# A change to a kernel

A Trainium2 kernel in raw Bass. Each change is traced through the code before it is run; then its result is given, and at the end why.

## The inputs

The reference program's inputs, by name, type and shape:

~~~text
L0_attn_X: float32 [4, 1024, 128]
L0_attn_Wq: float32 [128, 128]
L0_attn_bq: float32 [128]
L0_attn_Wk: float32 [128, 128]
L0_attn_bk: float32 [128]
L0_attn_Wv: float32 [128, 128]
L0_attn_bv: float32 [128]
L0_attn_Wo: float32 [128, 128]
L0_attn_bo: float32 [128]
L0_ffn_Wqkv: float32 [6, 128, 3072]
L0_ffn_q_scale: float32 [6, 64]
L0_ffn_k_scale: float32 [6, 64]
L0_ffn_Wo: float32 [6, 1024, 128]
L0_ffn_ln_g: float32 [6, 128]
L0_ffn_ln_b: float32 [6, 128]
L0_ffn_W1: float32 [6, 128, 682]
L0_ffn_b1: float32 [6, 682]
L0_ffn_W2: float32 [6, 341, 128]
L0_ffn_b2: float32 [6, 128]
L0_c: float32 [4, 128]
L0_wmod: float32 [128, 768]
~~~

## The kernel

This version passes the check below. Parts that the changes do not touch are left out, as marked.

~~~python
from contextlib import ExitStack
import numpy as np
import concourse.bass as bass
from concourse import mybir
F32 = mybir.dt.float32
BF16 = mybir.dt.bfloat16
ALU = mybir.AluOpType
ACT = mybir.ActivationFunctionType
AX = mybir.AxisListType
P = 128
B, S, D = 4, 1024, 128
NT = S // P
H, DH = 16, 8
NL = 6
LH, LD = 16, 64
INNER = LH * LD
WIN = 32
FF = int(D * 4 * 2 / 3)
LN_EPS = 1e-5
MASKED = -1e30
QB = 64
KB = QB + WIN
CH = [(c * P, min(P, FF - c * P)) for c in range((FF + P - 1) // P)]
NPART = 3
NPROD = NPART * NPART * DH
MROW = 96
KROWS = MROW + 2
GH = 4
NG = B * H // GH
VW = 32
class Count:
    def __init__(self, sem, per=1):
        self.sem, self.per = sem, per
    def at(self, n, k=None):
        k = self.per if k is None else k
        if isinstance(n, tuple):
            base, off = n
            return base * self.per + (self.per * off + k)
        return self.per * n + k
    def wait(self, engine, n, k=None):
        engine.wait_ge(self.sem, self.at(n, k))
def build(nc, ins, out):
    pe, act, dve, pool, sp = nc.tensor, nc.scalar, nc.vector, nc.gpsimd, nc.sync
    whole = ExitStack()
    def sb(ctx, name, shape, dt=F32):
        return ctx.enter_context(nc.sbuf_tensor(name, shape, dt))
    def ps(ctx, name, shape, dt=F32):
        return ctx.enter_context(nc.psum_tensor(name, shape, dt))
    def count(ctx, name, per=1):
        return Count(ctx.enter_context(nc.semaphore(name)), per)
    X = sb(whole, "X", [P, B, NT, D])
    ident = sb(whole, "ident", [P, P])
    ident_b = sb(whole, "ident_b", [P, P], BF16)
# ... lines 54 to 60 left out
    first = ExitStack()
# ... lines 62 to 66 left out
    with ExitStack() as c:
# ... lines 68 to 83 left out
        for dst, src in ((cT[:, :], ins["cT"]), (wmod[:, :], ins["wmod"]), (X[:, :, :, :], x_dram),
                         (woT[:, :], ins["woT"]), (rows[:, 0, :], ins["bv"]), (rows[:, 1, :], ins["bo"])):
            sp.dma_start(dst, src).then_inc(s_in.sem, 16)
# ... lines 87 to 93 left out
        act.activation(sig[:, 0, :], cT[:, :], ACT.Exp, scale=-1.0).then_inc(s_e.sem, 1)
        n_v = 0
        def step(ins_):
            nonlocal n_v
            n_v += 1
            ins_.then_inc(s_v.sem, 1)
            dve.wait_ge(s_v.sem, n_v)
# ... lines 101 to 105 left out
        step(dve.tensor_tensor(out=sig[:, 0, :], in0=cT[:, :], in1=sig[:, 2, :], op=ALU.mult))
        pe.wait_ge(s_v.sem, n_v)
        pe.wait_ge(s_in.sem, 16 * 6)
        for j in range(6):
            mm = pe.matmul(p_mod[:, j, :], wmod[:, j * D:(j + 1) * D], sig[:, 0, :], start=True, stop=True)
        mm.then_inc(s_m.sem, 1)
# ... lines 112 to 116 left out
        step(dve.tensor_tensor(out=tmp[:, 0, :, :], in0=gates, in1=tmp[:, 0, :, :], op=ALU.max))
# ... lines 118 to 120 left out
        step(dve.tensor_tensor(out=gates, in0=tmp[:, 0, :, :], in1=tmp[:, 1, :, :], op=ALU.mult))
        for j in range(6):
# ... lines 123 to 128 left out
            act.activation(mod[:, j, :, :], p_bc[:, j, :, :], ACT.Copy).then_inc(s_mc.sem, 1)
        dve.wait_ge(s_mc.sem, 6)
        dve.tensor_copy(gate_b[:, :, :], mod[:, 5, :, :])
        nc.all_engine_barrier()
    CT = 4
    NC = B * NT // CT
    with ExitStack() as c:
        wT = [sb(c, f"w{n}T", [P, D]) for n in "qkv"]
        bias = sb(c, "bias_qk", [P, 2])
        stats = sb(c, "stats", [P, 2, CT, 6])
        mv = sb(c, "mv", [P, 2, CT, 2])
        power = sb(c, "power", [P, CT])
# ... lines 141 to 149 left out
        s_w = count(c, "s_w", 16)
# ... lines 151 to 161 left out
        for dst, src in ((wT[0][:, :], ins["wqT"]), (wT[1][:, :], ins["wkT"]), (wT[2][:, :], ins["wvT"]),
                         (bias[:, 0:1], ins["bq"]), (bias[:, 1:2], ins["bk"])):
            sp.dma_start(dst, src).then_inc(s_w.sem, 16)
        pool.memset(power[:, :], -0.5).then_inc(s_pw.sem, 1)
        pool.wait_ge(s_pw.sem, 1)
        pe.wait_ge(s_w.sem, 16 * 5)
        act.wait_ge(s_w.sem, 16 * 5)
# ... lines 169 to 194 left out
        def chunk(n, b, u, fresh):
# ... lines 196 to 199 left out
            for j in range(CT):
                mm = pe.transpose(p_t[:, u, j * P:(j + 1) * P], hn[:, u, j, :], ident[:, :])
            mm.then_inc(s_t.sem, 1)
# ... lines 203 to 205 left out
            act.activation(hT[:, u, :], p_t[:, u, :], ACT.Copy).then_inc(s_hT.sem, 1)
# ... lines 207 to 213 left out
            for j in range(CT):
                pe.matmul(p_v[:, u, j, :], hT[:, u, j * P:(j + 1) * P], wT[2][:, :], start=True, stop=False)
                mm = pe.matmul(p_v[:, u, j, :], ones[0:1, :], rows[:, 0, :], start=False, stop=True)
            mm.then_inc(s_vp.sem, 1)
            for i in range(2):
# ... lines 219 to 221 left out
                act.activation(full[:, u, i, :], p_qk[:, u, i, :], ACT.Identity,
                               bias=bias[:, i:i + 1]).then_inc(s_full.sem, 1)
            s_vp.wait(act, n)
            act.activation(VA[:, b, CT * u:CT * u + CT, :, 0:DH],
                           p_v[:, u, :, :].rearrange("p t (h d) -> p t h d", d=DH),
                           ACT.Copy).then_inc(s_va.sem, 1)
            for i in range(2):
# ... lines 229 to 234 left out
                dve.tensor_tensor(out=rest[:, i, :], in0=full[:, u, i, :], in1=parts[:, u, i, 0, :],
                                  op=ALU.subtract).then_inc(s_sp.sem, 1)
# ... lines 237 to 239 left out
                dve.tensor_tensor(out=parts[:, u, i, 2, :], in0=rest[:, i, :], in1=parts[:, u, i, 1, :],
                                  op=ALU.subtract).then_inc(s_sp.sem, 2)
                s_sp.wait(sp, n, k + 5)
# ... lines 243 to 249 left out
        for u in range(2):
            for i in range(2):
                s_pd[u][i].wait(sp, B - 1)
        nc.all_engine_barrier()
    with ExitStack() as c:
        QA = sb(c, "QA", [KROWS, 2, 2, GH, 512], BF16)
        KA = sb(c, "KA", [KROWS, 2, GH, S], BF16)
        VG = sb(c, "VG", [P, 2, NT, GH, VW])
        E = sb(c, "E", [P, 4, GH, 512])
        negmax = sb(c, "negmax", [P, 2, GH, 4])
        nm = sb(c, "nm", [GH * 4, 2, P])
        nmb = sb(c, "nmb", [GH * 4, 2, 2, P], BF16)
        OE = sb(c, "OE", [P, 2, 512])
# ... lines 263 to 266 left out
        HU = 16
        s_z = count(c, "s_z")
# ... lines 269 to 281 left out
        pool.memset(QA[:, :, :, :, :], 0.0).then_inc(s_z.sem, 1)
        pool.memset(VG[:, :, :, :, :], 0.0).then_inc(s_z.sem, 1)
        dve.memset(KA[:, :, :, :], 0.0).then_inc(s_z.sem, 1)
        dve.wait_ge(s_z.sem, 3)
        dve.memset(KA[MROW:KROWS, :, :, :], 1.0).then_inc(s_z.sem, 1)
        sp.wait_ge(s_z.sem, 4)
        pool.wait_ge(s_z.sem, 4)
        pe.wait_ge(s_z.sem, 4)
# ... lines 290 to 293 left out
        def load(n, b, hg, p, reuse):
            if reuse:
                s_st.wait(sp, add(n, -2))
            for i in range(NPART):
                for j in range(NPART):
# ... lines 299 to 304 left out
                    sp.dma_start(KA[r:r + DH, p, :, :], k[:, heads(hg), :]).then_inc(s_ld.sem, 16)
# ... lines 306 to 310 left out
        def max_unit(n, p, qh, i, reuse):
# ... lines 312 to 318 left out
            for j in range(2):
                mm = pe.matmul(p_max[:, slot, j * 512:(j + 1) * 512], QA[0:NPROD, p, qh, c_, qt * P:(qt + 1) * P],
                               KA[0:NPROD, p, c_, j * 512:(j + 1) * 512], start=True, stop=True)
            mm.then_inc(s_mx.sem, 1)
# ... lines 323 to 325 left out
        def max_rows(n, p, qh, reuse):
# ... lines 327 to 332 left out
            dve.tensor_copy(nm[:, qh, :], p_max[0:GH * 4, slot, 0:P]).then_inc(s_mr.sem, 1)
# ... lines 334 to 336 left out
            dve.tensor_copy(nmb[:, qh, 0, :], nm[:, qh, :]).then_inc(s_mb.sem, 1)
            s_mb.wait(dve, n, 2 * qh + 1)
            dve.tensor_tensor(out=nmb[:, qh, 1, :], in0=nm[:, qh, :], in1=nmb[:, qh, 0, :],
                              op=ALU.subtract).then_inc(s_mb.sem, 1)
            s_mb.wait(sp, n, 2 * qh + 2)
# ... lines 342 to 360 left out
        def weigh(n, p, s, reuse):
# ... lines 362 to 367 left out
            for c_ in range(GH):
                mm = pe.matmul(p_o[c_ * VW:(c_ + 1) * VW, qh, :], VG[:, p, kb, c_, :], E[:, s % 4, c_, :],
                               start=(kb == 0), stop=(kb == 7), skip_group_check=True)
            mm.then_inc(s_pv.sem, 1)
        def result(n, b, hg, qh, reuse):
# ... lines 373 to 377 left out
            for qt in range(4):
                mm = pe.transpose(p_o[:, qh, qt * P:(qt + 1) * P], OE[:, qh, qt * P:(qt + 1) * P], ident[:, :])
            mm.then_inc(s_ot.sem, 1)
# ... lines 381 to 386 left out
            dve.tensor_tensor(out=a, in0=o[:, :, :, 0:DH],
                              in1=rsum[:, qh, :, :].unsqueeze(3).broadcast_to([P, 4, GH, DH]),
                              op=ALU.mult).then_inc(s_ao.sem, 1)
        def group(n, p, at, nxt, prev, reuse):
            for s in range(16):
# ... lines 392 to 406 left out
                if s < 6:
                    lo, hi = HU * s // 6, HU * (s + 1) // 6
# ... lines 409 to 440 left out
        nc.all_engine_barrier()
    with ExitStack() as c:
# ... lines 443 to 447 left out
        power = sb(c, "power2", [P, B])
# ... lines 449 to 452 left out
        s_c = count(c, "s_c")
        s_t = count(c, "s_t2")
        s_tc = count(c, "s_tc")
        s_w = count(c, "s_w2")
# ... lines 457 to 459 left out
        pool.memset(power[:, :], -0.5).then_inc(s_pw.sem, 1)
        pool.wait_ge(s_pw.sem, 1)
        with nc.Fori(0, NT) as t:
            n = (t, 0)
            dve.tensor_scalar_mul(ao[:, :, :], AO[:, :, t, :], 1.0).then_inc(s_c.sem, 1)
            s_c.wait(pe, n)
            for b in range(B):
                mm = pe.transpose(p_t[:, b, :], ao[:, b, :], ident[:, :])
            mm.then_inc(s_t.sem, 1)
            s_t.wait(act, n)
            act.activation(aoT[:, :, :], p_t[:, :, :], ACT.Copy).then_inc(s_tc.sem, 1)
            s_tc.wait(pe, n)
            for b in range(B):
                pe.matmul(p_w[:, b, :], aoT[:, b, :], woT[:, :], start=True, stop=False)
                mm = pe.matmul(p_w[:, b, :], ones[0:1, :], rows[:, 1, :], start=False, stop=True)
            mm.then_inc(s_w.sem, 1)
            s_w.wait(dve, n)
# ... lines 477 to 482 left out
            sp.wait_ge(s_d.sem, s_d.at(n, 2))
            sp.dma_start(x_mid[:, :, t, :], gated[:, :, :]).then_inc(s_xm.sem, 16)
# ... lines 485 to 498 left out
            for b in range(B):
                i = dve.tensor_scalar(X[:, b, t, :], gated[:, b, :], mv[:, b, 0:1], rstd[:, b:b + 1],
                                      ALU.subtract, ALU.mult)
            i.then_inc(s_d.sem, 1)
            s_d.wait(dve, n, 6)
            dve.tensor_tensor(out=X[:, :, t, :], in0=X[:, :, t, :], in1=mod[:, 4, :, :], op=ALU.mult)\
                .then_inc(s_d.sem, 1)
            s_d.wait(dve, n, 7)
            s_xm.wait(dve, n)
            dve.tensor_tensor(out=X[:, :, t, :], in0=X[:, :, t, :], in1=mod[:, 3, :, :], op=ALU.add)\
                .then_inc(s_d.sem, 1)
            s_d.wait(dve, n, 8)
        nc.all_engine_barrier()
    first.close()
    layers(nc, ins, X, ident, ident_b, ones, spare, sb, ps, count)
    with ExitStack() as c:
        XM = sb(c, "XM", [P, B, NT, D])
        s_l = count(c, "s_l", 16)
        s_f = count(c, "s_f", 2)
        s_out = count(c, "s_out", 16)
        for b in range(B):
            sp.dma_start(XM[:, b, :, :], x_mid[:, b, :, :]).then_inc(s_l.sem, 16)
        for b in range(B):
            dve.tensor_tensor(out=X[:, b, :, :], in0=X[:, b, :, :],
                              in1=gate_b[:, b, :].unsqueeze(1).broadcast_to([P, NT, D]),
                              op=ALU.mult).then_inc(s_f.sem, 1)
            dve.wait_ge(s_f.sem, 2 * b + 1)
            dve.wait_ge(s_l.sem, 16 * B)
            dve.tensor_tensor(out=X[:, b, :, :], in0=X[:, b, :, :], in1=XM[:, b, :, :],
                              op=ALU.add).then_inc(s_f.sem, 1)
            s_f.wait(sp, b)
            sp.dma_start(out_dram[:, b, :, :], X[:, b, :, :]).then_inc(s_out.sem, 16)
        sp.wait_ge(s_out.sem, 16 * B)
    whole.close()
# ... lines 533 to 553 stand in the diff
    ss = sb(c, "ss", [P, 2, 2 * LH])
    rn = sb(c, "rn", [P, 2, 2 * LH])
    qT = sb(c, "qT", [P, 2, LH // 2, P])
    kT = sb(c, "kT", [P, B, LH // 2, WIN + P])
# ... lines 558 to 566 stand in the diff
    fst = sb(c, "fst", [P, B, 6])
    fmv = sb(c, "fmv", [P, B, 2])
# ... lines 569 to 598 stand in the diff
        if waited.get((e.engine, name), (-99, 0)) >= (d, k):
            return
        waited[e.engine, name] = (d, k)
        s[name].wait(e, (base, d), k)
    def wait(e, name, at, d, k=None):
# ... lines 604 to 612 stand in the diff
        def __init__(self):
            self.n, self.last = 0, [None] * NR
        def take(self, at):
            r = self.n % NR
            self.n += 1
            if self.last[r]:
                kind, name, d, k = self.last[r]
                if kind == "tile":
                    wait(pe, name, at, d, k)
                else:
                    waitf(pe, name, at, k, d)
            self.last[r] = None
# ... lines 625 to 690 stand in the diff
        wait(dve, "ad", at, d)
        wait(dve, "pw", at, d)
# ... lines 693 to 698 stand in the diff
        for j in range(4):
            r = ring.take(at)
            for i in range(4):
                mm = pe.transpose(R[:, r, i * P:(i + 1) * P], T1[:, p, (4 * j + i) * P:(4 * j + i + 1) * P], ident[:, :])
            inc(mm, "tq")
            wait(act, "tq", at, d, j + 1)
            src = R[:, r, :].rearrange("p (i n) -> p i n", i=4)
# ... lines 706 to 747 stand in the diff
        wait(dve, "pn", at, d - 2)
        inc(dve.reciprocal(sm[:, p, 1, :], sm[:, p, 0, :]), "rc")
        wait(pool, "rc", at, d)
# ... lines 751 to 767 stand in the diff
            for i in range(4):
                mm = pe.transpose(R[0:KB, r, i * P:(i + 1) * P], E[:, p, 4 * j + i, :], ident[:, :])
            inc(mm, "pt")
            wait(act, "pt", at, d, j + 1)
# ... lines 772 to 777 stand in the diff
            r = ring.take(at)
            for j in range(4):
                pair = 4 * hf + j
# ... lines 781 to 821 stand in the diff
        inc(mm, "f2")
        waitf(dve, "f2", at)
        inc(dve.tensor_copy(fx[:, :, :], R[:, r, :].rearrange("p (b n) -> p b n", b=B)), "f2e")
        ring.read(r, "f2e", -1, 1, "step")
        waitf(dve, "f2e", at)
        for b in range(B):
            i = dve.bn_stats(fst[:, b, :], fx[:, b, :])
        inc(i, "fst")
        waitf(dve, "fst", at, 1)
        dve.memset(spare[:, :], 0.0)
        for b in range(B):
            i = dve.bn_aggr(fmv[:, b, :], fst[:, b, :])
        inc(i, "fst")
        waitf(dve, "fst", at, 2)
        inc(dve.tensor_scalar_add(fmv[:, :, 1:2], fmv[:, :, 1:2], LN_EPS), "fst")
        waitf(pool, "fst", at, 3)
        inc(pool.tensor_tensor(out=frs[:, :], in0=fmv[:, :, 1], in1=power[:, 0:B], op=ALU.pow), "frs")
    def ff_norm(at):
        waitf(dve, "frs", at)
        for b in range(B):
            i = dve.tensor_scalar(fn[:, b, :], fx[:, b, :], fmv[:, b, 0:1], frs[:, b:b + 1],
                                  ALU.subtract, ALU.mult)
        inc(i, "fn")
        waitf(pe, "fn", at)
        r = ring.take(at)
        for b in range(B):
            mm = pe.transpose(R[:, r, b * P:(b + 1) * P], fn[:, b, :], ident[:, :])
        inc(mm, "f3")
        waitf(act, "f3", at)
        inc(act.activation(fnT[:, :], R[:, r, :], ACT.Identity, bias=ln[:, 1:2], scale=ln[:, 0:1]), "f3e")
        ring.read(r, "f3e", -1, 1, "step")
    def ff_up(at):
        waitf(pe, "f3e", at)
        for i, (lo, w) in enumerate(CH):
            rg = ring.take(at)
            inc(pe.matmul(R[0:w, rg, :], W1[:, FF + lo:FF + lo + w], fnT[:, :], start=True, stop=True), "ff")
# ... lines 858 to 870 stand in the diff
        waitf(pe, "hh", at)
        r = ring.take(at)
        for b in range(B):
            for i, (lo, w) in enumerate(CH):
                pe.matmul(R[:, r, b * P:(b + 1) * P], HH[0:w, i, b * P:(b + 1) * P], W2[0:w, i, :],
                          start=(i == 0), stop=False)
# ... lines 877 to 980 stand in the diff
    half = np.arange(0, LD, 2, dtype=f32)
    inv = (f32(1.0) / np.power(f32(10000.0), half / f32(LD))).astype(f32)
    t = np.arange(S, dtype=f32)
    fr = (t[:, None] * inv[None, :]).astype(f32)
    fr = np.concatenate([fr, fr], -1)
    base = ((half + f32(0.4 * LD)) / f32(1.4 * LD)).astype(f32)
    power = ((t - S // 2) / (WIN // 2)).astype(f32)
    sc = np.power(base[None, :], power[:, None]).astype(f32)
    sc = np.concatenate([sc, sc], -1)
    cos, sin = np.cos(fr).astype(f32), np.sin(fr).astype(f32)
    sign = np.where(np.arange(LD) < LD // 2, f32(-1), f32(1))
    q_k = []
# ... lines 993 to 999 stand in the diff
    ok = (k[None, :] >= i) & (k[None, :] <= i + WIN)
    m = np.zeros((P, NT, 4, KB), f32)
    m[~np.broadcast_to(ok[:, None, None, :], m.shape)] = MASKED
    pad = (q[:, None] < QB) & (k[None, :] < WIN)
    m[:, 0][np.broadcast_to(pad[:, None, :], (P, 4, KB))] = MASKED
    return rope, m.reshape(P, NT, 4 * KB)
def kernel(**inputs):
    import concourse.bacc as bacc
    from concourse.bass_utils import run_bass_kernel_spmd
    a = {k: np.asarray(v) for k, v in inputs.items()}
    rope, mask = tables()
    arrays = {
        "X": a["L0_attn_X"], "wqT": a["L0_attn_Wq"].T, "wkT": a["L0_attn_Wk"].T, "wvT": a["L0_attn_Wv"].T,
# ... lines 1013 to 1018 stand in the diff
    }
    arrays = {k: np.ascontiguousarray(v) for k, v in arrays.items()}
    nc = bacc.Bacc("TRN2", target_bir_lowering=False, num_devices=1)
    ins = {k: nc.dram_tensor(f"in_{k}", v.shape, mybir.dt.from_np(v.dtype), kind="ExternalInput").ap()
           for k, v in arrays.items()}
    out = nc.dram_tensor("out", (B, S, D), F32, kind="ExternalOutput").ap()
    build(nc, ins, out)
    r = run_bass_kernel_spmd(nc, [{f"in_{k}": v for k, v in arrays.items()}], core_ids=[0])
    return r.results[0]["out"]
~~~

## The check

Each version is built for the chip and then run in the instruction-level simulator with its race detector on. The run must end, and the outputs must be finite and agree with the reference within bounds. A version can fail by a data race, a semaphore race, a deadlock, NaN or inf, wrong values, a read of memory that it has not written, or a refusal by the build. The simulator fills memory that was never written with NaN and refuses most reads of bytes that still belong to an earlier tile.

## Change 1, to the kernel above

~~~diff
--- before.py
+++ after.py
@@ -533,21 +533,22 @@
 def layers(nc, ins, X, ident, ident_b, ones, spare, sb, ps, count):
     pe, act, dve, pool, sp = nc.tensor, nc.scalar, nc.vector, nc.gpsimd, nc.sync
     c = ExitStack()
-    Wqkv = sb(c, "Wqkv", [P, 3 * INNER])
-    Wo = sb(c, "Wo", [P, LH // 2, D])
+    Wqkv = sb(c, "Wqkv", [P, 2, 3 * INNER])
+    Wo = sb(c, "Wo", [P, 2, LH // 2, D])
+    qks = sb(c, "qks", [P, 2, 2, 2, LD])
     W1 = sb(c, "W1", [P, 2 * FF])
     W2 = sb(c, "W2", [P, len(CH), D])
     b1 = sb(c, "b1", [P, 2, len(CH)])
     b2 = sb(c, "b2", [1, D])
     ln = sb(c, "ln", [P, 2])
-    qks = sb(c, "qks", [P, 2, LD])
-    rope = sb(c, "rope", [P, 2, NT, 2, LD])
-    tab = sb(c, "tab", [P, 2, NT, 2, LD])
+    rope = sb(c, "rope", [P, NT, 2, 2, LD])
+    tab = sb(c, "tab", [P, 2, 2, LD])
     mask = sb(c, "mask", [P, NT, 4 * KB], BF16)
     power = sb(c, "power3", [P, 2 * LH])
+    begun = sb(c, "begun", [P, NT])
     xin = sb(c, "xin", [P, B, D])
     XS = sb(c, "XS", [P, B, WIN + P + 1])
-    QK = sb(c, "QK", [P, 2, 2 * INNER])
+    QK = sb(c, "QK", [P, 2 * INNER])
     SQ = sb(c, "SQ", [P, 2 * INNER])
     T1 = sb(c, "T1", [P, 2, 2 * INNER])
     T2 = sb(c, "T2", [P, 2 * INNER])
@@ -558,9 +559,9 @@
     E = sb(c, "Ew", [P, 2, LH, KB])
     mx = sb(c, "mx", [P, 2, LH])
     sm = sb(c, "sm", [P, 2, 2, LH])
-    V = sb(c, "V", [KB, 2, 2, INNER])
+    V = sb(c, "V", [KB, 2, INNER])
     ET = sb(c, "ET", [KB, LH, P])
-    OT = sb(c, "OT", [P, 2, LH // 2, P])
+    OT = sb(c, "OT", [P, LH // 2, P])
     x1 = sb(c, "x1", [P, B, D])
     FS = sb(c, "FS", [P, B, P + 1])
     fx = sb(c, "fx", [P, B, D])
@@ -569,30 +570,55 @@
     frs = sb(c, "frs", [P, B])
     fn = sb(c, "fn", [P, B, D])
     fnT = sb(c, "fnT", [P, B * P])
-    G = sb(c, "G", [P, B * P])
+    G = sb(c, "G", [P, 2, B * P])
     HH = sb(c, "HH", [P, len(CH), B * P])
     NR = 4
     R = ps(c, "R", [P, NR, 512])
     PS = ps(c, "PS", [P, 4, 512])
-    names = dict(xi=1, xT=1, hal=1, xs=2, qk=4, qke=4, sq=1, t1=1, t2=1, ss=2, pw=1, ad=1, no=1,
+    names = dict(xi=1, tab=1, xT=1, hal=1, xs=2, qk=4, qke=4, sq=1, t1=1, t2=1, ss=2, pw=1, ad=1, no=1,
                  tq=4, kh=1, te=4, s=2, mx=2, sub=2, ex=2, sum=1, rc=1, pn=1, vp=4, ve=4, pt=4, pe=4,
                  pv=2, oe=2, wo=1, x1=2, f1=1, fc=1, f1e=2, f2=1, f2e=1, fst=3, frs=1, fn=1, f3=1, f3e=1,
                  ff=6, g=3, hh=3, f5=1, fx=1)
     s = {k: count(c, "l_" + k, per) for k, per in names.items()}
-    s_w = count(c, "l_w", 16 * 13)
-    s_c = count(c, "l_c", 16)
-    s_tab = count(c, "l_tab", 4)
-    s_z = count(c, "l_z", 3)
+    s_wa = count(c, "l_wa", 16 * 7)
+    s_wf = count(c, "l_wf", 16 * 9)
+    s_c = count(c, "l_c", 16 * 2)
     s_one = count(c, "l_one")
-    sp.dma_start(rope[:, :, :, :, :], ins["rope"]).then_inc(s_c.sem, 16)
-    sp.dma_start(mask[:, :, :], ins["mask"]).then_inc(s_c.sem, 16)
-    pool.memset(power[:, :], -0.5).then_inc(s_one.sem, 1)
-    pool.wait_ge(s_one.sem, 1)
-    for e in (pe, dve):
-        e.wait_ge(s_c.sem, 32)
+    def load_attention(l, par):
+        hf = LD // 2
+        for dst, src in (
+            (Wqkv[:, par, :], ins["Wqkv"][l]),
+            (qks[:, par, 0, 0, :], ins["q_scale"][l].partition_broadcast(P)),
+            (qks[:, par, 0, 1, :], ins["k_scale"][l].partition_broadcast(P)),
+            (qks[:, par, 1, :, 0:hf], ins["qk_scale"][l, :, hf:LD].partition_broadcast(P)),
+            (qks[:, par, 1, :, hf:LD], ins["qk_scale"][l, :, 0:hf].partition_broadcast(P)),
+            (Wo[:, par, 0:4, :], ins["Wo"][l, 0:4 * P].rearrange("(a p) n -> p a n", p=P)),
+            (Wo[:, par, 4:8, :], ins["Wo"][l, 4 * P:8 * P].rearrange("(a p) n -> p a n", p=P)),
+        ):
+            sp.dma_start(dst, src).then_inc(s_wa.sem, 16)
+    def load_ff(l):
+        for dst, src in (
+            (W1[:, :], ins["W1"][l]),
+            (W2[:, 0:2, :], ins["W2"][l, 0:2 * P].rearrange("(a p) n -> p a n", p=P)),
+            (W2[0:FF - 2 * P, 2, :], ins["W2"][l, 2 * P:FF]),
+            *((b1[0:w, :, i], ins["b1"][l].rearrange("(i f) -> f i", i=2)[lo:lo + w]) for i, (lo, w) in enumerate(CH)),
+            (b2[:, :], ins["b2"][l].unsqueeze(0)),
+            (ln[:, 0:1], ins["ln_g"][l].unsqueeze(1)),
+            (ln[:, 1:2], ins["ln_b"][l].unsqueeze(1)),
+        ):
+            with nc.allow_non_contiguous_dma("small columns"):
+                sp.dma_start(dst, src).then_inc(s_wf.sem, 16)
     class At:
-        def __init__(self, tile, step, t, first):
-            self.tile, self.step, self.t, self.first = tile, step, t, first
+        def __init__(self, u, first=False):
+            self.u, self.first = u, first
+            self.tile = u * B
+            self.t, self.t_prev, self.t_next = u % NT, (u + NT - 1) % NT, (u + 1) % NT
+            self.layer, self.par = u // NT, u // NT % 2
+            self.par_prev = ((u + NT - 1) // NT + 1) % 2
+        def time(self, d):
+            return self.t if d >= 0 else self.t_prev
+        def parity(self, d):
+            return self.par if d >= 0 else self.par_prev
     waited = {}
     def wait_once(e, name, base, d, k):
         k = s[name].per if k is None else k
@@ -604,9 +630,7 @@
         if not (at.first and d < 0):
             wait_once(e, name, at.tile, d, k)
     def waitf(e, name, at, k=None, d=-1):
-        wait_once(e, name, at.step, d, k)
-    def time_of(at, d):
-        return at.t + d // B
+        wait_once(e, name, at.u, d, k)
     def inc(i, name, n=1):
         return i.then_inc(s[name].sem, n)
     class Ring:
@@ -625,66 +649,75 @@
             return r
         def read(self, r, name, d, k, kind="tile"):
             self.last[r] = (kind, name, d, k)
-        def next_body(self):
+        def next_step(self):
             self.last = [x and (x[0], x[1], x[2] - (B if x[0] == "tile" else 1), x[3]) for x in self.last]
     ring = Ring()
+    hc = D // 2
+    def read_input(at, t, prev):
+        if prev is not None:
+            wait(dve, "xT", at, prev)
+        inc(dve.tensor_scalar_mul(xin[:, :, :], X[:, :, t, :], 1.0), "xi")
+    def step_start(at):
+        s_wa.wait(pe, (at.layer, 0))
+        s_wa.wait(dve, (at.layer, 0))
+        wait(dve, "t2", at, -1)
+        inc(dve.tensor_tensor(out=tab[:, :, :, :], in0=rope[:, at.t, :, :, :], in1=qks[:, at.par, :, :, :],
+                              op=ALU.mult), "tab")
     def input_T(at, d):
-        b, t = d % B, time_of(at, d)
-        wait(dve, "xT", at, d - B)
-        inc(dve.tensor_scalar_mul(xin[:, b, :], X[:, b, t, :], 1.0), "xi")
+        b = d % B
         r = ring.take(at)
-        wait(pe, "xi", at, d)
+        waitf(pe, "xi", at, d=0)
         inc(pe.transpose(R[:, r, 0:P], xin[:, b, :], ident[:, :]), "xT")
-        wait(act, "vp", at, d - B)
-        inc(act.activation(XS[:, b, 0:WIN + 1], XS[:, b, P:P + WIN + 1], ACT.Copy), "hal")
+        wait(dve, "vp", at, d - B)
+        inc(dve.tensor_scalar(XS[:, b, 0:WIN + 1], XS[:, b, P:P + WIN + 1], begun[:, bass.ds(at.t, 1)], None,
+                              ALU.mult), "hal")
+        wait(act, "hal", at, d)
         wait(act, "xT", at, d)
-        wait(act, "hal", at, d)
-        hc = D // 2
         inc(act.activation(XS[0:hc, b, WIN:WIN + P], R[0:hc, r, 0:P], ACT.Copy), "xs")
         inc(act.activation(XS[hc:D, b, WIN + 1:WIN + 1 + P], R[hc:D, r, 0:P], ACT.Copy), "xs")
         ring.read(r, "xs", d, 2)
-    def project_qk(at, d):
-        b, p = d % B, d % 2
+    def project_qk(at, d, js):
+        b = d % B
         wait(pe, "xs", at, d)
-        for j in range(4):
+        for j in js:
             r = ring.take(at)
-            inc(pe.matmul(R[:, r, :], XS[:, b, WIN:WIN + P], Wqkv[:, j * 512:(j + 1) * 512],
+            inc(pe.matmul(R[:, r, :], XS[:, b, WIN:WIN + P], Wqkv[:, at.par, j * 512:(j + 1) * 512],
                           start=True, stop=True), "qk")
             wait(act, "qk", at, d, j + 1)
             if j == 0:
-                wait(act, "t2", at, d - 2)
-            inc(act.activation(QK[:, p, j * 512:(j + 1) * 512], R[:, r, :], ACT.Copy), "qke")
+                wait(act, "t2", at, d - 1)
+            inc(act.activation(QK[:, j * 512:(j + 1) * 512], R[:, r, :], ACT.Copy), "qke")
             ring.read(r, "qke", d, j + 1)
-    def rotate(at, d):
-        p, t = d % 2, time_of(at, d)
+    def view_qk(a):
+        return a.rearrange("p (i h e) -> p i h e", i=2, e=LD)
+    def square(at, d):
         wait(act, "qke", at, d)
         wait(act, "ss", at, d - 1, 1)
-        inc(act.activation(SQ[:, :], QK[:, p, :], ACT.Square), "sq")
-        q = QK[:, p, :].rearrange("p (i h e) -> p i h e", i=2, e=LD)
-        t1 = T1[:, p, :].rearrange("p (i h e) -> p i h e", i=2, e=LD)
-        t2 = T2[:, :].rearrange("p (i h e) -> p i h e", i=2, e=LD)
-        tb = tab[:, :, t, :, :]
+        inc(act.activation(SQ[:, :], QK[:, :], ACT.Square), "sq")
+    def rotate_cos(at, d):
         wait(dve, "qke", at, d)
         wait(dve, "tq", at, d - 2)
-        inc(dve.tensor_tensor(out=t1, in0=q, in1=tb[:, 0].unsqueeze(2).broadcast_to([P, 2, LH, LD]),
-                              op=ALU.mult), "t1")
+        waitf(dve, "tab", at, d=0)
+        inc(dve.tensor_tensor(out=view_qk(T1[:, d % 2, :]), in0=view_qk(QK[:, :]),
+                              in1=tab[:, 0].unsqueeze(2).broadcast_to([P, 2, LH, LD]), op=ALU.mult), "t1")
+    def rotate_sin(at, d):
+        p, hf = d % 2, LD // 2
+        q, t2 = view_qk(QK[:, :]), view_qk(T2[:, :])
         wait(dve, "ad", at, d - 1)
-        hf = LD // 2
         for j in range(2):
             i = dve.tensor_tensor(out=t2[:, :, :, j * hf:(j + 1) * hf], in0=q[:, :, :, (1 - j) * hf:(2 - j) * hf],
-                                  in1=tb[:, 1, :, j * hf:(j + 1) * hf].unsqueeze(2).broadcast_to([P, 2, LH, hf]),
+                                  in1=tab[:, 1, :, j * hf:(j + 1) * hf].unsqueeze(2).broadcast_to([P, 2, LH, hf]),
                                   op=ALU.mult)
         inc(i, "t2")
         wait(pool, "t2", at, d)
-        wait(pool, "t1", at, d)
         inc(pool.tensor_tensor(out=T1[:, p, :], in0=T1[:, p, :], in1=T2[:, :], op=ALU.add), "ad")
+    def norms(at, d):
+        p = d % 2
         wait(dve, "sq", at, d)
-        wait(dve, "pw", at, d - 2)
         inc(dve.reduce_sum(ss[:, p, :], SQ[:, :].rearrange("p (h e) -> p h e", e=LD), axis=AX.X), "ss")
         wait(dve, "ss", at, d, 1)
         inc(dve.tensor_scalar_max(ss[:, p, :], ss[:, p, :], 1e-24), "ss")
         wait(pool, "ss", at, d, 2)
-        wait(pool, "no", at, d - 2)
         inc(pool.tensor_tensor(out=rn[:, p, :], in0=ss[:, p, :], in1=power[:, :], op=ALU.pow), "pw")
     def normalise(at, d):
         p = d % 2
@@ -693,6 +726,11 @@
         t1 = T1[:, p, :].rearrange("p (h e) -> p h e", e=LD)
         inc(dve.tensor_tensor(out=t1, in0=t1, in1=rn[:, p, :].unsqueeze(2).broadcast_to([P, 2 * LH, LD]),
                               op=ALU.mult), "no")
+    def halo_k(at, d):
+        b = d % B
+        wait(dve, "s", at, d - 1)
+        inc(dve.tensor_scalar(kT[:, b, :, 0:WIN], kT[:, b, :, P:P + WIN], begun[:, bass.ds(at.time(d), 1)], None,
+                              ALU.mult), "kh")
     def transpose_qk(at, d):
         b, p = d % B, d % 2
         wait(pe, "no", at, d)
@@ -706,42 +744,42 @@
             if j < 2:
                 inc(act.activation(qT[:, p, 4 * j:4 * j + 4, :], src, ACT.Copy), "te")
             else:
-                if j == 2:
-                    inc(act.activation(kT[:, b, :, 0:WIN], kT[:, b, :, P:P + WIN], ACT.Copy), "kh")
-                    wait(act, "kh", at, d)
+                wait(act, "kh", at, d)
                 inc(act.activation(kT[:, b, 4 * j - 8:4 * j - 4, WIN:WIN + P], src, ACT.Copy), "te")
             ring.read(r, "te", d, j + 1)
-    def scores(at, d):
-        b, p, t = d % B, d % 2, time_of(at, d)
+    def scores(at, d, hf):
+        b, p = d % B, d % 2
         wait(pe, "te", at, d)
-        for hf in range(2):
-            wait(pe, "sub", at, d - 1, hf + 1)
-            for par in range(2):
-                bank = 2 * hf + par
-                pe.matmul(PS[:, bank, 0:4 * KB], ident_b[:, :], mask[:, t, :], start=True, stop=False,
-                          skip_group_check=True)
-                o = par * LD
-                for g in range(2):
-                    for j in range(4):
-                        pair = 4 * hf + j
-                        mm = pe.matmul(PS[g * QB:(g + 1) * QB, bank, j * KB:(j + 1) * KB],
-                                       qT[o:o + LD, p, pair, g * QB:(g + 1) * QB],
-                                       kT[o:o + LD, b, pair, g * QB:g * QB + KB],
-                                       start=False, stop=True, skip_group_check=True)
-            inc(mm, "s")
-            view = PS[:, 2 * hf:2 * hf + 2, 0:4 * KB].rearrange("p a (j k) -> p a j k", k=KB)
-            m = mx[:, p, 8 * hf:8 * hf + 8].rearrange("p (a j) -> p a j", a=2)
-            e = E[:, p, 8 * hf:8 * hf + 8, :].rearrange("p (a j) k -> p a j k", a=2)
-            wait(dve, "s", at, d, hf + 1)
-            inc(dve.reduce_max(m, view, axis=AX.X), "mx")
-            wait(dve, "mx", at, d, hf + 1)
-            if hf == 0:
-                wait(dve, "pt", at, d - 2)
-            inc(dve.tensor_tensor(out=e, in0=view, in1=m.unsqueeze(3).broadcast_to([P, 2, 4, KB]),
-                                  op=ALU.subtract), "sub")
-            wait(act, "sub", at, d, hf + 1)
-            ee = E[:, p, 8 * hf:8 * hf + 8, :]
-            inc(act.activation(ee, ee, ACT.Exp), "ex")
+        wait(pe, "kh", at, d)
+        wait(pe, "sub", at, d - 1, hf + 1)
+        for par in range(2):
+            bank, o = 2 * hf + par, par * LD
+            pe.matmul(PS[:, bank, 0:4 * KB], ident_b[:, :], mask[:, at.time(d), :], start=True, stop=False,
+                      skip_group_check=True)
+            for g in range(2):
+                for j in range(4):
+                    pair = 4 * hf + j
+                    mm = pe.matmul(PS[g * QB:(g + 1) * QB, bank, j * KB:(j + 1) * KB],
+                                   qT[o:o + LD, p, pair, g * QB:(g + 1) * QB],
+                                   kT[o:o + LD, b, pair, g * QB:g * QB + KB],
+                                   start=False, stop=True, skip_group_check=True)
+        inc(mm, "s")
+        view = PS[:, 2 * hf:2 * hf + 2, 0:4 * KB].rearrange("p a (j k) -> p a j k", k=KB)
+        m = mx[:, p, 8 * hf:8 * hf + 8].rearrange("p (a j) -> p a j", a=2)
+        e = E[:, p, 8 * hf:8 * hf + 8, :].rearrange("p (a j) k -> p a j k", a=2)
+        wait(dve, "s", at, d, hf + 1)
+        inc(dve.reduce_max(m, view, axis=AX.X), "mx")
+        wait(dve, "mx", at, d, hf + 1)
+        if hf == 0:
+            wait(dve, "pt", at, d - 2)
+        inc(dve.tensor_tensor(out=e, in0=view, in1=m.unsqueeze(3).broadcast_to([P, 2, 4, KB]),
+                              op=ALU.subtract), "sub")
+    def exponentials(at, d, hf):
+        wait(act, "sub", at, d, hf + 1)
+        e = E[:, d % 2, 8 * hf:8 * hf + 8, :]
+        inc(act.activation(e, e, ACT.Exp), "ex")
+    def divide(at, d):
+        p = d % 2
         wait(dve, "ex", at, d)
         inc(dve.reduce_sum(sm[:, p, 0, :], E[:, p, :, :], axis=AX.X), "sum")
         wait(dve, "sum", at, d)
@@ -751,17 +789,18 @@
         inc(pool.tensor_tensor(out=E[:, p, :, :], in0=E[:, p, :, :],
                                in1=sm[:, p, 1, :].unsqueeze(2).broadcast_to([P, LH, KB]), op=ALU.mult), "pn")
     def project_v(at, d):
-        b, p = d % B, d % 2
+        b = d % B
         for j in range(4):
             g, half = divmod(j, 2)
             r = ring.take(at)
             inc(pe.matmul(R[0:KB, r, :], XS[:, b, g * QB:g * QB + KB],
-                          Wqkv[:, 2 * INNER + half * 512:2 * INNER + (half + 1) * 512], start=True, stop=True), "vp")
+                          Wqkv[:, at.parity(d), 2 * INNER + half * 512:2 * INNER + (half + 1) * 512],
+                          start=True, stop=True), "vp")
             wait(act, "vp", at, d, j + 1)
-            inc(act.activation(V[:, p, g, half * 512:(half + 1) * 512], R[0:KB, r, :], ACT.Copy), "ve")
+            inc(act.activation(V[:, g, half * 512:(half + 1) * 512], R[0:KB, r, :], ACT.Copy), "ve")
             ring.read(r, "ve", d, j + 1)
-    def attend(at, d):
-        b, p, t = d % B, d % 2, time_of(at, d)
+    def transpose_e(at, d):
+        p = d % 2
         wait(pe, "pn", at, d)
         for j in range(4):
             r = ring.take(at)
@@ -772,6 +811,8 @@
             inc(act.activation(ET[:, 4 * j:4 * j + 4, :], R[0:KB, r, :].rearrange("p (i n) -> p i n", i=4),
                                ACT.Copy), "pe")
             ring.read(r, "pe", d, j + 1)
+    def attend(at, d):
+        b = d % B
         wait(pe, "ve", at, d)
         for hf in range(2):
             wait(pe, "pe", at, d, 2 * hf + 2)
@@ -781,41 +822,44 @@
                 for g in range(2):
                     for par in range(2):
                         mm = pe.matmul(R[par * LD:(par + 1) * LD, r, j * P + g * QB:j * P + (g + 1) * QB],
-                                       V[:, p, g, (2 * pair + par) * LD:(2 * pair + par + 1) * LD],
+                                       V[:, g, (2 * pair + par) * LD:(2 * pair + par + 1) * LD],
                                        ET[:, 8 * hf + 4 * par + j, g * QB:(g + 1) * QB], start=True, stop=True,
                                        skip_group_check=True)
             inc(mm, "pv")
             wait(act, "pv", at, d, hf + 1)
-            inc(act.activation(OT[:, p, 4 * hf:4 * hf + 4, :], R[:, r, :].rearrange("p (j n) -> p j n", j=4),
+            inc(act.activation(OT[:, 4 * hf:4 * hf + 4, :], R[:, r, :].rearrange("p (j n) -> p j n", j=4),
                                ACT.Copy), "oe")
             ring.read(r, "oe", d, hf + 1)
-        wait(pe, "oe", at, d)
         r = ring.take(at)
         for pair in range(LH // 2):
-            mm = pe.matmul(R[:, r, 0:D], OT[:, p, pair, :], Wo[:, pair, :], start=(pair == 0),
+            wait(pe, "oe", at, d, pair // 4 + 1)
+            mm = pe.matmul(R[:, r, 0:D], OT[:, pair, :], Wo[:, at.parity(d), pair, :], start=(pair == 0),
                            stop=(pair == LH // 2 - 1))
         inc(mm, "wo")
         wait(dve, "wo", at, d)
+        t = at.time(d)
         inc(dve.tensor_tensor(out=x1[:, b, :], in0=R[:, r, 0:D], in1=X[:, b, t, :], op=ALU.add), "x1")
         ring.read(r, "x1", d, 1)
         wait(dve, "x1", at, d, 1)
         inc(dve.tensor_scalar_mul(X[:, b, t, :], x1[:, b, :], 1.0), "x1")
     def ff_shift(at):
         r = ring.take(at)
-        wait(pe, "x1", at, -1, 2) if not at.first else None
+        wait(pe, "x1", at, -1, 2)
         for b in range(B):
             mm = pe.transpose(R[:, r, b * P:(b + 1) * P], x1[:, b, :], ident[:, :])
         inc(mm, "f1")
-        hc = D // 2
+        waitf(dve, "f1", at)
+        inc(dve.tensor_scalar(FS[hc:D, :, 0:1], FS[hc:D, :, P:P + 1], begun[hc:D, bass.ds(at.t_prev, 1)], None,
+                              ALU.mult), "fc")
+        waitf(act, "fc", at)
         waitf(act, "f1", at)
-        inc(act.activation(FS[hc:D, :, 0:1], FS[hc:D, :, P:P + 1], ACT.Copy), "fc")
-        waitf(act, "fc", at)
         src = R[:, r, :].rearrange("p (b n) -> p b n", b=B)
         inc(act.activation(FS[0:hc, :, 0:P], src[0:hc], ACT.Copy), "f1e")
         inc(act.activation(FS[hc:D, :, 1:P + 1], src[hc:D], ACT.Copy), "f1e")
         ring.read(r, "f1e", -1, 2, "step")
     def ff_stats(at):
         waitf(pe, "f1e", at)
+        waitf(pe, "fc", at)
         r = ring.take(at)
         for b in range(B):
             mm = pe.transpose(R[:, r, b * P:(b + 1) * P], FS[:, b, 0:P], ident[:, :])
@@ -858,13 +902,13 @@
             ra = ring.take(at)
             inc(pe.matmul(R[0:w, ra, :], W1[:, lo:lo + w], fnT[:, :], start=True, stop=True), "ff")
             waitf(act, "ff", at, 2 * i + 1)
-            if i > 0:
-                waitf(act, "hh", at, i)
-            inc(act.activation(G[0:w, :], R[0:w, rg, :], ACT.Gelu, bias=b1[0:w, 1, i:i + 1]), "g")
+            if i > 1:
+                waitf(act, "hh", at, i - 1)
+            inc(act.activation(G[0:w, i % 2, :], R[0:w, rg, :], ACT.Gelu, bias=b1[0:w, 1, i:i + 1]), "g")
             ring.read(rg, "g", -1, i + 1, "step")
             waitf(dve, "ff", at, 2 * i + 2)
             waitf(dve, "g", at, i + 1)
-            inc(dve.scalar_tensor_tensor(HH[0:w, i, :], R[0:w, ra, :], b1[0:w, 0, i:i + 1], G[0:w, :],
+            inc(dve.scalar_tensor_tensor(HH[0:w, i, :], R[0:w, ra, :], b1[0:w, 0, i:i + 1], G[0:w, i % 2, :],
                                          ALU.add, ALU.mult), "hh")
             ring.read(ra, "hh", -1, i + 1, "step")
     def ff_down(at):
@@ -877,104 +921,129 @@
             mm = pe.matmul(R[:, r, b * P:(b + 1) * P], ones[0:1, :], b2[:, :], start=False, stop=True)
         inc(mm, "f5")
         waitf(dve, "f5", at)
-        xt = X[:, :, at.t - 1, :]
+        xt = X[:, :, at.t_prev, :]
         inc(dve.tensor_tensor(out=xt, in0=xt, in1=R[:, r, :].rearrange("p (b n) -> p b n", b=B),
                               op=ALU.add), "fx")
         ring.read(r, "fx", -1, 1, "step")
         ring.n += 2
-    def body(at, n_new=B, ff=True, n_old=B):
+    def step(at, new=True, slots=B, ff=True):
         waited.clear()
-        for d in range(n_old):
-            new = d < n_new
+        if new:
+            step_start(at)
+        for d in range(slots):
+            mid = (d >= 2 or not at.first) and (new or d < 2)
+            old = (d >= 3 or not at.first) and (new or d < 3)
+            f = ff and d == 3
             if new:
                 input_T(at, d)
+                if d == B - 1:
+                    read_input(at, at.t_next, d)
             else:
                 ring.n += 1
-            back1 = (d - 1 >= 0 or not at.first) and d - 1 < n_new
-            back2 = (d - 2 >= 0 or not at.first) and d - 2 < n_new
-            if back1:
-                transpose_qk(at, d - 1)
+            if new and (d > 0 or not at.first):
+                normalise(at, d - 1)
+            elif not new and d == 0:
+                normalise(at, d - 1)
+            if mid:
+                halo_k(at, d - 2)
+                transpose_qk(at, d - 2)
             else:
                 ring.n += 4
-            if new:
-                project_qk(at, d)
-                rotate(at, d)
+            if f:
+                if isinstance(at.u, int):
+                    s_wf.wait(pe, (at.u - 1) // NT)
+                    s_wf.wait(act, (at.u - 1) // NT)
+                    s_wf.wait(dve, (at.u - 1) // NT)
+                else:
+                    for e in (pe, act, dve):
+                        s_wf.wait(e, ((at.u + (NT - 1)) // NT, -1))
+                ff_shift(at)
+            if old:
+                project_v(at, d - 3)
             else:
                 ring.n += 4
-            if ff and d == 2:
-                ff_shift(at)
-            if ff and d == 3:
-                ff_norm(at)
-            if back2:
-                project_v(at, d - 2)
+            if f:
+                ff_stats(at)
+            if old:
+                transpose_e(at, d - 3)
             else:
                 ring.n += 4
-            if ff and d == 3:
+            if mid:
+                scores(at, d - 2, 0)
+                scores(at, d - 2, 1)
+                exponentials(at, d - 2, 0)
+            if f:
+                ff_norm(at)
+            if new:
+                project_qk(at, d, (0, 1))
+            if mid:
+                exponentials(at, d - 2, 1)
+            if f:
                 ff_up(at)
-            if back1:
-                scores(at, d - 1)
-            if ff and d == 2:
-                ff_stats(at)
-            if ff and d == 3:
+            if new:
+                project_qk(at, d, (2,))
+            if f:
                 ff_down(at)
-            if back2:
-                attend(at, d - 2)
+            if new:
+                project_qk(at, d, (3,))
+                square(at, d)
+                rotate_cos(at, d)
             else:
-                ring.n += 7
+                ring.n += 4
+            if mid:
+                divide(at, d - 2)
             if new:
-                normalise(at, d)
-    with nc.Fori(0, NL) as l:
-        nw = 0
-        for dst, src in (
-            (Wqkv[:, :], ins["Wqkv"][l]),
-            (qks[:, 0, :], ins["q_scale"][l].partition_broadcast(P)),
-            (qks[:, 1, :], ins["k_scale"][l].partition_broadcast(P)),
-            (Wo[:, :, :], ins["Wo"][l].rearrange("(a p) n -> p a n", p=P)),
-            (W1[:, :], ins["W1"][l]),
-            (W2[:, 0:2, :], ins["W2"][l, 0:2 * P].rearrange("(a p) n -> p a n", p=P)),
-            (W2[0:FF - 2 * P, 2, :], ins["W2"][l, 2 * P:FF]),
-            *((b1[0:w, :, i], ins["b1"][l].rearrange("(i f) -> f i", i=2)[lo:lo + w]) for i, (lo, w) in enumerate(CH)),
-            (b2[:, :], ins["b2"][l].unsqueeze(0)),
-            (ln[:, 0:1], ins["ln_g"][l].unsqueeze(1)),
-            (ln[:, 1:2], ins["ln_b"][l].unsqueeze(1)),
-        ):
-            with nc.allow_non_contiguous_dma("small columns"):
-                sp.dma_start(dst, src).then_inc(s_w.sem, 16)
-            nw += 1
-        assert 16 * nw == s_w.per
-        pool.memset(XS[:, :, :], 0.0).then_inc(s_z.sem, 1)
-        pool.memset(kT[:, :, :, P:P + WIN], 0.0).then_inc(s_z.sem, 1)
-        pool.memset(FS[:, :, :], 0.0).then_inc(s_z.sem, 1)
-        for e in (dve, pe, act):
-            s_w.wait(e, (l, 0))
-        s_z.wait(act, (l, 0))
-        hf = LD // 2
-        for i in range(2):
-            dve.tensor_tensor(out=tab[:, 0, :, i, :], in0=rope[:, 0, :, i, :],
-                              in1=qks[:, i, :].unsqueeze(1).broadcast_to([P, NT, LD]),
-                              op=ALU.mult).then_inc(s_tab.sem, 1)
-            for j in range(2):
-                k = dve.tensor_tensor(out=tab[:, 1, :, i, j * hf:(j + 1) * hf],
-                                      in0=rope[:, 1, :, i, j * hf:(j + 1) * hf],
-                                      in1=qks[:, i, (1 - j) * hf:(2 - j) * hf].unsqueeze(1).broadcast_to([P, NT, hf]),
-                                      op=ALU.mult)
-            k.then_inc(s_tab.sem, 1)
-        s_tab.wait(dve, (l, 0))
-        tile0, step0 = l * (NT * B), l * NT
-        ring.n, ring.last = 0, [None] * NR
-        body(At(tile0, step0, 0, True), ff=False)
-        ring.next_body()
-        start = (ring.n % NR, list(ring.last))
-        with nc.Fori(1, NT) as t:
-            body(At(tile0 + t * B, step0 + t, t, False))
-            ring.next_body()
-            assert start == (ring.n % NR, ring.last), (start, ring.n % NR, ring.last)
-        end = At(tile0 + NT * B, step0 + NT, NT, False)
-        body(end, n_new=0, ff=False, n_old=2)
-        waited.clear()
-        for f in (ff_shift, ff_stats, ff_norm, ff_up, ff_down):
-            f(end)
-        nc.all_engine_barrier()
+                rotate_sin(at, d)
+                norms(at, d)
+            if old:
+                attend(at, d - 3)
+            else:
+                ring.n += 3
+        ring.next_step()
+    sp.dma_start(rope[:, :, :, :, :], ins["rope"]).then_inc(s_c.sem, 16)
+    sp.dma_start(mask[:, :, :], ins["mask"]).then_inc(s_c.sem, 16)
+    load_attention(0, 0)
+    load_ff(0)
+    s_wa.wait(sp, 0)
+    load_attention(1, 1)
+    pool.memset(power[:, :], -0.5).then_inc(s_one.sem, 1)
+    pool.memset(XS[:, :, :], 0.0).then_inc(s_one.sem, 1)
+    pool.memset(kT[:, :, :, P:P + WIN], 0.0).then_inc(s_one.sem, 1)
+    pool.memset(FS[:, :, :], 0.0).then_inc(s_one.sem, 1)
+    pool.memset(begun[:, 0:1], 0.0).then_inc(s_one.sem, 1)
+    pool.memset(begun[:, 1:NT], 1.0).then_inc(s_one.sem, 1)
+    for e in (pool, dve, act, pe):
+        e.wait_ge(s_one.sem, 6)
+    for e in (pe, dve):
+        s_c.wait(e, 0)
+    steps = NL * NT
+    read_input(At(0, True), 0, None)
+    step(At(0, True), ff=False)
+    start = (ring.n % NR, list(ring.last))
+    with nc.Fori(1, steps, engines=[e.engine for e in (pe, act, dve, pool)]) as u:
+        step(At(u))
+        assert start == (ring.n % NR, ring.last), (start, ring.n % NR, ring.last)
+    end = At(steps)
+    step(end, new=False, slots=3, ff=False)
+    ring.last = [x and (x[0], x[1], x[2] + (B if x[0] == "tile" else 1), x[3]) for x in ring.last]
+    for e in (pe, act, dve):
+        s_wf.wait(e, NL - 1)
+    for f in (ff_shift, ff_stats, ff_norm, ff_up, ff_down):
+        f(end)
+    def reload_ff(l):
+        wait_at = (l * NT, -1)
+        if isinstance(l, int):
+            sp.wait_ge(s["f5"].sem, s["f5"].at(l * NT - 1))
+        else:
+            s["f5"].wait(sp, wait_at)
+        load_ff(l)
+    with nc.Fori(1, NL - 1, engines=[sp.engine]) as l:
+        reload_ff(l)
+        s["wo"].wait(sp, (l * (NT * B), -1))
+        s_wa.wait(sp, (l, 0))
+        load_attention(l + 1, (l + 1) % 2)
+    reload_ff(NL - 1)
+    nc.all_engine_barrier()
     c.close()
 def tables():
     f32 = np.float32
@@ -993,7 +1062,7 @@
     for scale in (sc * f32(8.0), (f32(1.0) / sc).astype(f32)):
         q_k.append(np.stack([cos * scale, sin * sign * scale]))
     r = np.stack(q_k, 2)
-    rope = np.ascontiguousarray(r.reshape(2, NT, P, 2, LD).transpose(2, 0, 1, 3, 4)).astype(f32)
+    rope = np.ascontiguousarray(r.reshape(2, NT, P, 2, LD).transpose(2, 1, 0, 3, 4)).astype(f32)
     q = np.arange(P)
     k = np.arange(KB)
     i = q[:, None] % QB
@@ -1013,6 +1082,7 @@
         "woT": a["L0_attn_Wo"].T, "bq": a["L0_attn_bq"].reshape(D, 1), "bk": a["L0_attn_bk"].reshape(D, 1),
         "bv": a["L0_attn_bv"].reshape(1, D), "bo": a["L0_attn_bo"].reshape(1, D),
         "Wqkv": a["L0_ffn_Wqkv"], "q_scale": a["L0_ffn_q_scale"], "k_scale": a["L0_ffn_k_scale"],
+        "qk_scale": np.stack([a["L0_ffn_q_scale"], a["L0_ffn_k_scale"]], 1),
         "Wo": a["L0_ffn_Wo"], "ln_g": a["L0_ffn_ln_g"], "ln_b": a["L0_ffn_ln_b"], "W1": a["L0_ffn_W1"],
         "b1": a["L0_ffn_b1"], "W2": a["L0_ffn_W2"], "b2": a["L0_ffn_b2"], "cT": a["L0_c"].T,
         "wmod": a["L0_wmod"], "rope": rope, "mask": mask.astype(mybir.dt.np(BF16)),
~~~

### Trace

1. Hunks in order.
   - Buffers: `Wqkv`, `Wo`, `qks` gain a parity axis; `rope` is reordered; `tab` shrinks to one time; `begun` is new; `QK`, `V`, `OT` become single; `G` becomes double.
   - Semaphores: `tab` is new; `s_w` becomes `s_wa` (16*7) and `s_wf` (16*9); `s_c` has per 32; `s_z` and `s_tab` go.
   - `load_attention`, `load_ff` and `At` over a flat step `u` (0..47).
   - `read_input` and `step_start`; halos `hal`, `kh`, `fc` move from ACT to DVE, scaled by `begun`.
   - Rotation, norm, score, divide and attend pieces are split; several waits are removed.
   - `ff_up` uses `G[0:w, i % 2, :]`.
   - `step` has a three-slot lag; compute engines and SP get separate loops.
   - `tables` transposes by (2,1,0,3,4); `qk_scale` is a new input.

2. Space. Growth: Wqkv 12288, Wo 4096, qks 1536, G 2048, begun 32, or 20000 bytes. Shrinkage: tab 7168, QK 8192, V 8192, OT 4096, or 27648. The layers' total falls by 7648 bytes, so it fits where the old one did.

3. DMA counts. `load_attention` has Wqkv, four qks and two Wo: 7. `load_ff` has W1, W2 twice, b1 three times (FF=341 gives 3 chunks), b2 and ln twice: 9. Both match. The four qks pieces cover `[par,0,0]`, `[par,0,1]` and both halves of `[par,1]`, halves swapped, the same product that the old `tab[:, 1]` code formed. `rope` is now (P, NT, cos/sin, q/k, LD), agreeing with `rope[:, at.t, :, :, :]`.

4. Could a load overwrite weights in use? SP at l=1: f5 wait is 8*1-1+1 = 8, the feed-forward of time 7, executed in step 8 slot 3. PE reached f5 after `hh`, which follows `g` and `f3e`, so W1, W2, b1, b2 and ln of layer 0 are all read. Then `wo` for tile 31 (step 8 slot 2) precedes `load_attention(2, 0)`. Parity 0's last readers are project_v and wo of tiles 29 to 31, addressed by `par_prev`: at u=8, (15//8+1)%2 = 0. At u=9 it is (16//8+1)%2 = 1. Closed by the `wo` wait.

5. Waits on weights. `s_wf` at u=1 is 144*(8//8)=144; u=8 gives 144; u=9 gives 288; the tail uses `NL - 1`, 864. `s_wa` at u=8 is 224. Can in-flight loads mix counts? SP waits `s_wa.wait(sp, 0)` before layer 1 and `s_wa.wait(sp, (l, 0))` before layer l+1, so a sum cannot be met by the wrong load. The Trainium skill's DMA page warns about two transfers sharing one semaphore; here each wait takes the complete total of the whole batch. SP's loop l=1..4 loads attention 2..5 and FF 1..4, then FF 5.

6. Input. `xi` is 1 before step 0; step u waits u+1; `read_input` in slot 3 waits `xT` of tile 3 before overwriting `xin`. At u=7 it reads time 0, whose feed-forward update ran in step 1. At u=47 it reads time 0 once more, unused but written.

7. Is the XS halo safe on DVE? `wait(dve, "vp", at, d - B)`: tile d-4's project_v was issued in slot d-1, and its PE reads cover project_qk too. ACT waits `hal` before `xs`. The memset covers XS fully, behind `s_one` 6. `begun[:,0]` = 0 resets each layer, replacing the per-layer memset. `begun` is a [P,1] scalar starting at the same partition as its input, also at 64 for FS.

8. kT halo: `halo_k` waits `s` of the preceding tile, which is past tile d-4's scores; ACT waits `kh` before writing columns 32..159; PE waits `kh` and `te`. Columns 128..159 are memset before the first trip.

9. `tab`: step_start waits `t2` of the last tile; `t1` precedes `t2` on strict-FIFO DVE. `rotate_cos` waits `tab`. Dropped pool wait on `t1`: `t2` comes later on the same DVE queue, so it covers it.

10. QK single. ACT writes after `t2` of d-1, which covers both DVE readers. What of ACT's own `square` of d-1? `hal` of tile d follows norms(d-1) on DVE, which waited `sq`, and ACT waits `hal`. Ordered.

11. Removed waits in `norms`: ss[p] was read by the pool for d-2, and `normalise(d-2)` waited `pw` one slot before. rn[p] was read by that same normalise, ahead of the `ss` increment the pool waits for. Both remain ordered.

12. V, ET and OT single. ACT writes V after `vp` of tile d; PE issued attend(d-1) earlier, and the Trainium skill's tensor engine page says MATMULs complete in program order. OT is written after `pv`, behind wo of d-1. `wait(pe, "oe", at, d, pair // 4 + 1)` gives 1 for pairs 0–3, 2 for 4–7, matching each half.

13. qT[p] has no wait of its own; `tq` of tile d follows scores(d-1) on PE, which closes it. T1[p]: `tq` of d-2 is issued earlier in slot d. E[p]: `pt` of d-2 was issued one slot earlier; `pn` of d-2 guards `sm`.

14. Ring: a slot takes 1+4+4+4+4+3 = 20, and FF adds 1+1+1+6+1+2 = 12; both are 0 mod 4. After step 0 the last four are `qke` 4, `oe` 1, `oe` 2 and `x1`; after a loop body they are the same, so the assert holds. No bank is retaken before its recorded reader is waited for. Scores use four PS banks, guarded by `sub` of d-1.

15. Could a wait name a later increment? Slot order is input, normalise(d-1), halo and transposes(d-2), project_v and transpose_e(d-3), scores(d-2), project_qk, divide(d-2), rotate, attend(d-3). transpose_e(d-3) needs `pn` from divide in slot d-1; rotate_cos needs `tq` of d-2 in this slot; all waits point backward. SP only delays a load by finished work.

16. Feed-forward: `ff_shift` waits `x1` of tile -1, made in slot 2. x1[0] is rewritten in slot 3 after DVE waited `f1`. `fc` runs after DVE waited the preceding `f2`; ACT then waits `fc`. G: at i=2, `hh` 1 frees G[0]. Across steps, f3e follows the earlier `hh` through PE.

17. Tail: u=48, t_prev=7, par_prev=(55//8+1)%2=1, layer 5's parity. Slots 0..2 finish tiles -3..-1: normalise(-1) in slot 0, transposes of -2 and -1, attend of -3 to -1. `ring.last` is shifted back before the FF calls, so its bases match `end`.

18. Builder handling of `Fori(..., engines=...)`, symbolic `//` and `%`, and dynamic `begun` columns is not shown; no printed line contradicts it.

19. Nothing found breaks ordering, values or space. The riskiest access is the parity reload of `Wqkv` during another layer; `s["wo"].wait(sp, (l * (NT * B), -1))` closes it. The forecast is a pass, with residual doubt over builder support and lines left out.

Verdict before the run: it passes the check (chance of passing: 77 in 100).

### Result

The version passed the check.

## Why change 1 passed

A near version failed with a semaphore race:

~~~text
SemaphoreRace: DVE (I-5621) waits for semaphore $192 l_wa >= 112, which can be met by SP (I-5583) (incremented it to 16), SP (I-5584) (incremented it to 32), SP (I-5585) (incremented it to 48), SP (I-5586) (incremented it to 64), SP (I-5587) (incremented it to 80), SP (I-5588) (incremented it to 96), SP (I-5589) (incremented it to 112) and also by SP (I-5599) (incremented it to 128), SP (I-5600) (incremented it to 144), SP (I-5601) (incremented it to 160), SP (I-5602) (incremented it to 176), SP (I-5603) (incremented it to 192), SP (I-5604) (incremented it to 208), SP (I-5605) (incremented it to 224): on hardware the wait may pass after either.
~~~

From that version to this one:

~~~diff
--- before.py
+++ after.py
@@ -615,6 +615,5 @@
             self.t, self.t_prev, self.t_next = u % NT, (u + NT - 1) % NT, (u + 1) % NT
             self.layer, self.par = u // NT, u // NT % 2
-            self.par_prev = (u + NT - 1) // NT
-            self.par_prev = (self.par_prev + 1) % 2
+            self.par_prev = ((u + NT - 1) // NT + 1) % 2
         def time(self, d):
             return self.t if d >= 0 else self.t_prev
@@ -643,5 +642,8 @@
             if self.last[r]:
                 kind, name, d, k = self.last[r]
-                (wait if kind == "tile" else lambda e, nm, a, dd, kk: waitf(e, nm, a, kk, dd))(pe, name, at, d, k)
+                if kind == "tile":
+                    wait(pe, name, at, d, k)
+                else:
+                    waitf(pe, name, at, k, d)
             self.last[r] = None
             return r
@@ -654,5 +656,5 @@
     def read_input(at, t, prev):
         if prev is not None:
-            wait(pe if False else dve, "xT", at, prev)
+            wait(dve, "xT", at, prev)
         inc(dve.tensor_scalar_mul(xin[:, :, :], X[:, :, t, :], 1.0), "xi")
     def step_start(at):
@@ -929,6 +931,4 @@
         if new:
             step_start(at)
-        if ff:
-            pass
         for d in range(slots):
             mid = (d >= 2 or not at.first) and (new or d < 2)
@@ -1005,4 +1005,5 @@
     load_attention(0, 0)
     load_ff(0)
+    s_wa.wait(sp, 0)
     load_attention(1, 1)
     pool.memset(power[:, :], -0.5).then_inc(s_one.sem, 1)
@@ -1040,4 +1041,5 @@
         reload_ff(l)
         s["wo"].wait(sp, (l * (NT * B), -1))
+        s_wa.wait(sp, (l, 0))
         load_attention(l + 1, (l + 1) % 2)
     reload_ff(NL - 1)
~~~

The place likeliest to break is the shared weight semaphore. `load_attention` issues seven DMAs, each adding 16 to `l_wa`, and the startup code loads layers 0 and 1 into the two parities. DVE and PE wait for 112 in step 0.

Without `s_wa.wait(sp, 0)`, SP queues the second batch while the first is in flight. The message shows it: DVE's wait for 112 can be met by SP I-5583 to I-5589 (16 to 112) and also by I-5599 to I-5605 (128 to 224). The gap holds the nine `load_ff` DMAs, which use another semaphore.

The DMA skill page gives the rule: DMAs in flight on one semaphore fill each other's count, since each transfer's engines finish independently. So 112 would not prove that layer 0's weights had landed.

The wait makes SP start layer 1 only at 112. In the loop, `s_wa.wait(sp, (l, 0))` demands 224 at l = 1 before layer 2 loads; the version without only that line was not run. The near version's other differing lines leave the values unchanged. Overwriting a parity still in use is a separate risk, kept off by `s["wo"].wait(sp, (l * (NT * B), -1))`.

On a chip. No chip run of this version is shown, and a pass in the simulator leaves that open.

The trace in hindsight. The forecast was right. Step 5 decided it: SP waits `s_wa.wait(sp, 0)` before layer 1 and `s_wa.wait(sp, (l, 0))` before layer l+1, "so a sum cannot be met by the wrong load". That is the fault the near version shows. The last step ranked the parity overwrite, closed by the `wo` wait, as riskier; that is a real but different risk.

Step 15 is wrong in one detail: its slot order puts divide(d-2) before rotate, but the code calls `rotate_cos(at, d)` before `divide(at, d - 2)` and only `rotate_sin(at, d)` after it. Its conclusion, that all waits point backward, still holds. Recounted and correct: 112 and 144 per batch, 224 and 864, ring takes of 20 and 12, 20000 against 27648 bytes.

Step 18 left builder support for `engines=`, symbolic `//` and `%`, and dynamic `begun` columns open; the build and simulator pass settle that.

To carry over. When a change prefetches a second batch of DMAs on a semaphore that consumers wait on for the first batch's total, check that the second batch starts only after that total has been reached, as when the issuing queue itself waits for it, or only after every consumer's wait for it has passed.
